# A change to a kernel

A Trainium2 kernel in Tile for eight cores. Each change is traced through the code before it is run; then its result is given, and at the end why.

## The inputs

From the reference program:

~~~python
kernel_name = 'mk_conv_preact_d2_conv_nchw256_r2_5adcac'
_drawn_inputs = setup_float32
def setup_float32(seed: int=0):
    np.random.seed(seed)
    _w = jnp.asarray
    def _rec_inputs():
        import jax
        import jax.numpy as jnp
        _gk = jax.random.key(0)
        x = -0.0003929 + 0.9999 * jax.random.normal(jax.random.fold_in(_gk, 1), (16, 128, 32, 32), jnp.float32)
        return x
    x = _rec_inputs()
    def _L0_conv_setup():
        import jax, jax.numpy as jnp
        import numpy as np
        from jax import lax
        BN_EPS = 1e-05
        key = jax.random.key(0)
        ks = jax.random.split(key, 4)
        B, C1, H, W = (16, 128, 32, 32)
        E, C2, K = (4, 128, 3)
        x = jax.random.normal(ks[0], (B, C1, H, W), dtype=jnp.float32)
        w_route = jax.random.normal(ks[1], (E, C1), dtype=jnp.float32) * 0.02
        b_route = jnp.zeros((E,), dtype=jnp.float32)
        w_experts = jax.random.normal(ks[2], (E, C2, C1, K, K), dtype=jnp.float32) * 0.02
        bn_gamma = jnp.ones((C2,), dtype=jnp.float32)
        bn_beta = jnp.zeros((C2,), dtype=jnp.float32)
        bn_mean = jnp.zeros((C2,), dtype=jnp.float32)
        bn_var = jnp.ones((C2,), dtype=jnp.float32)
        return {'x': x, 'w_route': w_route, 'b_route': b_route, 'w_experts': w_experts, 'bn_gamma': bn_gamma, 'bn_beta': bn_beta, 'bn_mean': bn_mean, 'bn_var': bn_var}
    _L0_conv_all = _L0_conv_setup()
    _L0_conv_in = {k: v for k, v in _L0_conv_all.items() if k in ('w_route', 'b_route', 'w_experts', 'bn_gamma', 'bn_beta', 'bn_mean', 'bn_var')}
    del _L0_conv_all
    def _L1_conv_setup():
        import jax, jax.numpy as jnp
        import numpy as np
        key = jax.random.key(0)
        kx, kw = jax.random.split(key)
        x = jax.random.normal(kx, (32, 128, 56, 56), dtype=jnp.float32)
        W = jax.random.normal(kw, (128, 128, 3, 3), dtype=jnp.float32)
        return {'x': x, 'W': W}
    _L1_conv_all = _L1_conv_setup()
    _L1_conv_in = {k: v for k, v in _L1_conv_all.items() if k in ('W',)}
    del _L1_conv_all
    return {'x': x, 'L0_conv_w_route': _L0_conv_in['w_route'], 'L0_conv_b_route': _L0_conv_in['b_route'], 'L0_conv_w_experts': _L0_conv_in['w_experts'], 'L0_conv_bn_gamma': _L0_conv_in['bn_gamma'], 'L0_conv_bn_beta': _L0_conv_in['bn_beta'], 'L0_conv_bn_mean': _L0_conv_in['bn_mean'], 'L0_conv_bn_var': _L0_conv_in['bn_var'], 'L1_conv_W': _L1_conv_in['W']}
def setup_float32(seed=0):
    import zlib
    import numpy as np
    out = dict(_drawn_inputs(seed))
    spreads = {'L0_conv_b_route': (0.0, 0.381),
     'L0_conv_bn_gamma': (1.0, 0.2),
     'L0_conv_bn_beta': (0.0, 0.1),
     'L0_conv_bn_mean': (0.0, 0.1),
     'L0_conv_bn_var': (1.0, 0.2)}
    factors = {'L0_conv_w_route': 52.774}
    for name, (base, spread) in spreads.items():
        noise = np.random.default_rng([zlib.crc32(name.encode()), seed]).standard_normal(out[name].shape)
        drawn = base * np.exp(spread * noise) if base else spread * noise
        out[name] = jnp.asarray(drawn.astype(out[name].dtype))
    for name, factor in factors.items():
        out[name] = (out[name] * factor).astype(out[name].dtype)
    return out
def setup_inputs():
    return {k: jnp.asarray(v).astype(jnp.bfloat16) for k, v in setup_float32(0).items()}
~~~

## The kernel

This version passes the check below.

~~~python
from concourse import bass, mybir
from concourse.replica_groups import get_dma_mask_from_physical, logical_to_physical_core_id
BF = mybir.dt.bfloat16
F32 = mybir.dt.float32
ALU = mybir.AluOpType
ACTF = mybir.ActivationFunctionType
ENG = mybir.EngineType
TAPS = [4, 3, 5, 1, 0, 2, 7, 6, 8]
HW = 1024
def input_shard_spec():
    return {"x": (("core_a", "core_b", "hbm"), None, None, None)}
def kernel(tc, ins, outs):
    nc = tc.nc
    out = outs[0]
    x = ins["x"].rearrange("b c h w -> b c (h w)")
    w_exp = ins["L0_conv_w_experts"].rearrange("e co ci kh kw -> co e (ci kh kw)")
    w2d = ins["L1_conv_W"].rearrange("co ci kh kw -> co (ci kh kw)")
    outr = out.rearrange("(r s) c h w -> s c r (h w)", s=2)
    QP = 256
    NPC = HW // QP
    pieces = [(s, q) for s in range(2) for q in range(NPC)]
    with tc.sbuf_pool(name="sb", bufs=1) as pool, tc.psum_pool(name="pp", bufs=1) as pp:
        xt = [pool.tile([128, HW], BF, name=f"xt{s}") for s in range(2)]
        x1 = [pool.tile([128, HW], BF, name=f"x1_{s}") for s in range(2)]
        h = [pool.tile([128, 32, 32], BF, name=f"h{s}") for s in range(2)]
        h2 = [pool.tile([128, 32, 32], BF, name=f"h2_{s}") for s in range(2)]
        wch = [pool.tile([128, 4, 288], BF, name=f"wch{g}") for g in range(4)]
        wT = [pool.tile([128, 9, 128], BF, name=f"wT{g}") for g in range(4)]
        wmix = [pool.tile([128, 9, 128], BF, name=f"wmix{s}") for s in range(2)]
        w2s = pool.tile([128, 1152], BF, name="w2s")
        w2T = pool.tile([128, 9, 128], BF, name="w2T")
        wr = pool.tile([4, 128], BF, name="wr")
        prm = pool.tile([4, 128], BF, name="prm")
        bcol = pool.tile([4, 1], BF, name="bcol")
        ob = [pool.tile([128, HW], BF, name=f"ob{s}") for s in range(2)]
        recvn = [pool.tile([128, 3, QP], BF, name=f"recvn{p}") for p in range(len(pieces))]
        recvf = [pool.tile([128, 4, QP], BF, name=f"recvf{p}") for p in range(len(pieces))]
        def f1(name):
            return pool.tile([128, 1], F32, name=name)
        with tc.collective(replica_groups=[list(range(8))], shared_outs=[t[:] for t in recvn + recvf], sems=13) as cc, \
                tc.manual_schedule(engines={ENG.PE, ENG.Activation, ENG.DVE, ENG.Pool, ENG.SP}):
            for hh in range(2):
                nc.sync.dma_start(out=xt[0][:, hh * 512:(hh + 1) * 512], in_=x[0][:, hh * 512:(hh + 1) * 512])
            for g in range(4):
                nc.sync.dma_start(out=wch[g][:], in_=w_exp[:, :, 288 * g:288 * (g + 1)])
                if g == 0:
                    nc.sync.dma_start(out=wr[:], in_=ins["L0_conv_w_route"][:, :])
                if g == 1:
                    nc.sync.dma_start(out=bcol[:], in_=ins["L0_conv_b_route"][:, None])
            for i, k in enumerate(("gamma", "beta", "mean", "var")):
                nc.sync.dma_start(out=prm[i:i + 1, :], in_=ins[f"L0_conv_bn_{k}"][None, :])
            nc.sync.dma_start(out=xt[1][:], in_=x[1])
            nc.sync.dma_start(out=w2s[:], in_=w2d)
            junk = pool.tile([128, 256], BF, name="junk")
            nc.vector.memset(junk[:], 0.0)
            eps = f1("eps")
            nc.vector.memset(eps[:], 1e-5)
            nhalf = f1("nhalf")
            nc.vector.memset(nhalf[:], -0.5)
            ident = pool.tile([128, 128], BF, name="ident")
            nc.gpsimd.memset(ident[:], 0.0)
            nc.gpsimd.affine_select(out=ident[:], in_=ident[:], compare_op=ALU.not_equal, fill=1.0, base=0, pattern=[[-1, 128]], channel_multiplier=1)
            gmat = pool.tile([128, 32, 4], F32, name="gmat")
            nc.gpsimd.memset(gmat[:], 1.0 / 4)
            nc.gpsimd.affine_select(out=gmat[:], in_=gmat[:], compare_op=ALU.is_ge, fill=0.0, base=0, pattern=[[-4, 32], [0, 4]], channel_multiplier=1)
            nc.gpsimd.affine_select(out=gmat[:], in_=gmat[:], compare_op=ALU.is_ge, fill=0.0, base=3, pattern=[[4, 32], [0, 4]], channel_multiplier=-1)
            G = gmat[:].rearrange("p a b -> p (a b)")
            gmat16 = pool.tile([128, 128], BF, name="gmat16")
            nc.gpsimd.tensor_copy(gmat16[:], G)
            rep = pool.tile([4, 4, 32], BF, name="rep")
            nc.gpsimd.memset(rep[:], 0.0)
            nc.gpsimd.affine_select(out=rep[:], in_=rep[:], compare_op=ALU.not_equal, fill=1.0, base=0, pattern=[[-1, 4], [0, 32]], channel_multiplier=1)
            repm = rep[:].rearrange("p a b -> p (a b)")
            warm = f1("warm")
            nc.scalar.activation(out=warm[:], in_=eps[:], func=ACTF.Silu)
            mask1 = pool.tile([128, 32], F32, name="mask1")
            nc.vector.tensor_reduce(out=mask1[:], in_=ident[:].rearrange("p (e j) -> p j e", e=4), axis=mybir.AxisListType.X, op=ALU.add)
            mask = pool.tile([128, 32], F32, name="mask")
            nc.vector.tensor_scalar(out=mask[:], in0=mask1[:], scalar1=0.5, scalar2=0.0, op0=ALU.mult, op1=ALU.add)
            def big(name, dt=F32):
                return pp.tile([128, 512 if dt is F32 else 1024], dt, name=name, tag="mm", bufs=7)
            wps = big("wps")
            for _ in range(15):
                nc.tensor.matmul(wps[:, 0:256], junk[:, 0:128], junk[:], start=True, stop=True)
            sm = pp.tile([128, 512], F32, name="sm", tag="sm")
            GP, ZZ = 0, 8
            class GN:
                def __init__(self, name, col, split=False):
                    self.name, self.col, self.split = name, col, split
                    self.gp = sm[:, col:col + 2]
                def aggr(self, st):
                    self.mv = pool.tile([128, 2], F32, name=f"mv_{self.name}")
                    nc.vector.bn_aggr(out=self.mv[:], in_=st[:].rearrange("p a b -> p (a b)"))
                    mv = self.mv
                    nc.vector.scalar_tensor_tensor(out=mv[:, 1:2], in0=mv[:, 0:1], scalar=mv[:, 0:1], in1=mv[:, 1:2], op0=ALU.mult, op1=ALU.add)
                    if self.split:
                        self.hl = pool.tile([128, 4], BF, name=f"hl_{self.name}")
                        nc.vector.tensor_copy(self.hl[:, 0:2], mv[:])
                        nc.vector.tensor_tensor(out=self.hl[:, 2:4], in0=mv[:], in1=self.hl[:, 0:2], op=ALU.subtract)
                def group(self):
                    if self.split:
                        nc.tensor.matmul(self.gp, gmat16[:], self.hl[:, 0:2], start=True, stop=False)
                        nc.tensor.matmul(self.gp, gmat16[:], self.hl[:, 2:4], start=False, stop=True)
                        return
                    nc.tensor.matmul(self.gp, G, self.mv[:], start=True, stop=True)
                def var(self):
                    gp = self.gp
                    nv = f1(f"nv_{self.name}")
                    nc.vector.tensor_scalar(out=nv[:], in0=gp[:, 0:1], scalar1=gp[:, 0:1], scalar2=gp[:, 1:2], op0=ALU.mult, op1=ALU.subtract)
                    self.v = f1(f"v_{self.name}")
                    nc.vector.scalar_tensor_tensor(out=self.v[:], in0=nv[:], scalar=0.0, in1=eps[:], op0=ALU.min, op1=ALU.subtract, reverse1=True)
                    self.gs = pool.tile([128, 2], F32, name=f"gs_{self.name}")
                    nc.vector.tensor_copy(self.gs[:], gp)
                def rsqrt(self):
                    self.rs = f1(f"rs_{self.name}")
                    nc.gpsimd.tensor_tensor(out=self.rs[:], in0=self.v[:], in1=nhalf[:], op=ALU.pow)
                def absrsqrt(self):
                    gp = self.gp
                    nv = f1(f"nv_{self.name}")
                    nc.vector.tensor_scalar(out=nv[:], in0=gp[:, 0:1], scalar1=gp[:, 0:1], scalar2=gp[:, 1:2], op0=ALU.mult, op1=ALU.subtract)
                    self.gs = pool.tile([128, 2], F32, name=f"gs_{self.name}")
                    nc.vector.tensor_copy(self.gs[:], gp)
                    self.rs = f1(f"rs_{self.name}")
                    nc.scalar.activation(out=self.rs[:], in_=nv[:], func=ACTF.Abs_reciprocal_sqrt, scale=-1.0, bias=eps[:])
                def norm(self, dst, src, lo, hi, eng=nc.vector):
                    eng.tensor_scalar(out=dst[:].rearrange("p a b -> p (a b)")[:, lo:hi], in0=src[:, lo:hi], scalar1=self.gs[:, 0:1], scalar2=self.rs[:], op0=ALU.subtract, op1=ALU.mult)
            ga = [GN("a0", GP), GN("a1", GP + 2, True)]
            gb = [GN("b0", GP + 4, True), GN("b1", GP + 6)]
            st1 = [pool.tile([128, 2, 6], F32, name=f"st1_{s}") for s in range(2)]
            st2 = [pool.tile([128, 5, 6], F32, name=f"st2_{s}") for s in range(2)]
            xn = [pool.tile([128, 1], BF, name=f"xn{s}") for s in range(2)]
            th = [f1("th0"), f1("th1")]
            ms = [pool.tile([128, 32], BF, name=f"ms{s}") for s in range(2)]
            wrep = pool.tile([128, 128], BF, name="wrep")
            bh = f1("bh")
            xm = [f1("xm0"), f1("xm1")]
            nmr = [f1("nmr0"), f1("nmr1")]
            def stat1(s, hh):
                nc.vector.bn_stats(out=st1[s][:, hh, :], in_=xt[s][:, hh * 512:(hh + 1) * 512])
            def centred(s):
                nc.vector.tensor_tensor(out=xm[s][:], in0=ga[s].mv[:, 0:1], in1=ga[s].gs[:, 0:1], op=ALU.subtract)
            def pooled(s):
                nc.vector.tensor_tensor(out=xn[s][:], in0=xm[s][:], in1=ga[s].rs[:], op=ALU.mult)
            def zdot(s):
                nc.tensor.matmul(sm[:, ZZ + s:ZZ + s + 1], wrep[:], xn[s][:], start=True, stop=True)
            def gate(s):
                nc.scalar.activation(out=th[s][:], in_=sm[:, ZZ + s:ZZ + s + 1], func=ACTF.Tanh, scale=0.5, bias=bh[:])
            def shift(s):
                nc.vector.scalar_tensor_tensor(out=nmr[s][:], in0=ga[s].gs[:, 0:1], scalar=-1.0, in1=ga[s].rs[:], op0=ALU.mult, op1=ALU.mult)
            def gate_mask(s):
                nc.vector.scalar_tensor_tensor(out=ms[s][:], in0=mask[:], scalar=th[s][:], in1=mask[:], op0=ALU.mult, op1=ALU.add)
            def wtr(g, tg):
                wv = wch[g][:].rearrange("p e (ci t) -> p t e ci", t=9)
                tp = big("tp", BF)
                for k in range(3):
                    nc.tensor.transpose(tp[:, k * 128:(k + 1) * 128], wv[:, TAPS[3 * tg + k]], ident[:])
                return tp
            def wcp(g, tg, tp, eng):
                dst = wT[g][:, 3 * tg:3 * tg + 3, :].rearrange("p a b -> p (a b)")
                if eng == "v":
                    nc.vector.tensor_copy(dst, tp[:, 0:384])
                else:
                    nc.scalar.copy(dst, tp[:, 0:384])
            def mix(s, t0, n, eng):
                mp = big("mp")
                for g in range(4):
                    nc.tensor.matmul(mp[32 * g:32 * g + 32, 0:128 * n], ms[s][:], wT[g][:, t0:t0 + n, :].rearrange("p a b -> p (a b)"), start=True, stop=True, tile_position=(0, 32 * g))
                dst = wmix[s][:, t0:t0 + n, :].rearrange("p a b -> p (a b)")
                if eng == "v":
                    nc.vector.tensor_copy(dst, mp[:, 0:128 * n])
                else:
                    nc.scalar.copy(dst, mp[:, 0:128 * n])
            def conv(src, wt, r0, r1, hook=None, res=None, ps=None, taps=range(9)):
                ps = big("ps") if ps is None else ps
                pv = ps[:, 0:(r1 - r0) * 32].rearrange("p (a b) -> p a b", b=32)
                for i in taps:
                    t = TAPS[i]
                    dy, dx = t // 3 - 1, t % 3 - 1
                    a, b = max(r0, -dy), min(r1, 32 - dy)
                    c, d = max(0, -dx), min(32, 32 - dx)
                    nc.tensor.matmul(pv[:, a - r0:b - r0, c:d], wt[:, i, :], src[:, a + dy:b + dy, c + dx:d + dx], start=(i == 0), stop=(i == 8 and res is None))
                    if hook and hook[0] == i:
                        hook[1]()
                if res is not None:
                    nc.tensor.matmul(ps[:, 0:(r1 - r0) * 32], ident[:], res, start=False, stop=True)
                return ps
            psum1, sil = {}, {}
            rows1 = [[(0, 8), (8, 16), (16, 24), (24, 28), (28, 32)], [(0, 8), (8, 16), (16, 20), (20, 24), (24, 28), (28, 32)]]
            def span1(s, i):
                r0, r1 = rows1[s][i]
                return r0 * 32, r1 * 32
            def pe1(s, i, hook=None, taps=range(9)):
                psum1[s, i] = conv(h[s], wmix[s], *rows1[s][i], hook, ps=psum1.get((s, i)), taps=taps)
            def act1(s, i):
                lo, hi = span1(s, i)
                sil[s, i] = pool.tile([128, QP], BF, name="sl", tag="sl", bufs=4)
                nc.scalar.activation(out=sil[s, i][:, 0:hi - lo], in_=psum1[s, i][:, 0:hi - lo], func=ACTF.Silu, bias=bb[:], scale=inv[:], accum_out=sq5[:, 0:1] if (s, i) == LAST else None)
            def add1(s, i):
                lo, hi = span1(s, i)
                nc.vector.tensor_tensor(out=x1[s][:, lo:hi], in0=xt[s][:, lo:hi], in1=sil[s, i][:, 0:hi - lo], op=ALU.add)
            def bn1(s, i):
                lo, hi = span1(s, i)
                nc.vector.bn_stats(out=st2[s][:, i, :], in_=x1[s][:, lo:hi])
            sq5 = pool.tile([128, 2], F32, name="sq5")
            xs5 = f1("xs5")
            sqj = pool.tile([128, 128], BF, name="sqj")
            gma = pool.tile([128, 128], BF, name="gma")
            gmb = pool.tile([128, 128], F32, name="gmb")
            LAST = (1, len(rows1[1]) - 1)
            def group_weights():
                nc.gpsimd.tensor_scalar(out=gma[:], in0=G, scalar1=(HW - 128) / HW, scalar2=0.0, op0=ALU.mult, op1=ALU.add)
                nc.gpsimd.tensor_scalar(out=gmb[:], in0=G, scalar1=1.0 / HW, scalar2=0.0, op0=ALU.mult, op1=ALU.add)
            def last_x():
                nc.vector.tensor_reduce(out=xs5[:], in_=xt[1][:, HW - 128:HW], axis=mybir.AxisListType.X, op=ALU.add)
            def last_squares():
                xl = x1[1][:, HW - 128:HW]
                nc.vector.scalar_tensor_tensor(out=sqj[:], in0=xl, scalar=1.0, in1=xl, op0=ALU.mult, op1=ALU.mult, accum_out=sq5[:, 1:2])
            def rest_aggr():
                gb[1].mv = pool.tile([128, 2], F32, name="mv_b1")
                nc.vector.bn_aggr(out=gb[1].mv[:], in_=st2[1][:].rearrange("p a b -> p (a b)"))
            def rest_split():
                mv = gb[1].mv
                mq = pool.tile([128, 2], F32, name="mq_b1")
                nc.vector.scalar_tensor_tensor(out=mq[:, 1:2], in0=mv[:, 0:1], scalar=mv[:, 0:1], in1=mv[:, 1:2], op0=ALU.mult, op1=ALU.add)
                nc.vector.scalar_tensor_tensor(out=mq[:, 0:1], in0=xs5[:], scalar=1.0 / (HW - 128), in1=mv[:, 0:1], op0=ALU.mult, op1=ALU.add)
                gb[1].hl = pool.tile([128, 4], BF, name="hl_b1")
                nc.vector.tensor_copy(gb[1].hl[:, 0:2], mq[:])
                nc.vector.tensor_tensor(out=gb[1].hl[:, 2:4], in0=mq[:], in1=gb[1].hl[:, 0:2], op=ALU.subtract)
            def rest_group():
                nc.tensor.matmul(gb[1].gp, gma[:], gb[1].hl[:, 0:2], start=True, stop=False)
                nc.tensor.matmul(gb[1].gp, gma[:], gb[1].hl[:, 2:4], start=False, stop=False)
            def last_group():
                nc.tensor.matmul(gb[1].gp, gmb[:], sq5[:], start=False, stop=True)
            def pe2(s, q, hook=None, res=None):
                psum1[2 + s, q] = conv(h2[s], w2T, q * 8, q * 8 + 8, hook, res)
            def add2(s, q):
                lo, hi = q * QP, (q + 1) * QP
                nc.vector.tensor_tensor(out=ob[s][:, lo:hi], in0=psum1[2 + s, q][:, 0:QP], in1=x1[s][:, lo:hi], op=ALU.add)
            def copy2(s, q):
                nc.scalar.copy(ob[s][:, q * QP:(q + 1) * QP], psum1[2 + s, q][:, 0:QP])
            tps = {}
            def tr(g, tg):
                tps[g, tg] = wtr(g, tg)
            def cp(g, tg, eng):
                wcp(g, tg, tps[g, tg], eng)
            w2v = w2s[:].rearrange("p (ci t) -> p t ci", t=9)
            w2tp = []
            def w2tr(tg):
                tp = big("tp", BF)
                for k in range(3):
                    nc.tensor.transpose(tp[:, k * 128:(k + 1) * 128], w2v[:, TAPS[3 * tg + k]], ident[:])
                w2tp.append(tp)
            def w2sign(tg):
                nc.scalar.activation(out=w2T[:, 3 * tg:3 * tg + 3, :].rearrange("p a b -> p (a b)"), in_=w2tp[tg][:, 0:384], func=ACTF.Sign)
            stat1(0, 0)
            stat1(0, 1)
            ga[0].aggr(st1[0])
            tr(0, 0)
            aux = big("aux")
            nc.tensor.matmul(aux[:, 0:128], wr[:], repm, start=True, stop=True)
            ga[0].group()
            cp(0, 0, "a")
            nc.scalar.copy(wrep[:], aux[:, 0:128])
            ga[0].var()
            ga[0].rsqrt()
            centred(0)
            tr(0, 1)
            cp(0, 1, "v")
            tr(1, 0)
            cp(1, 0, "a")
            pooled(0)
            ga[0].norm(h[0], xt[0], 0, 288, nc.gpsimd)
            tr(1, 1)
            nc.tensor.matmul(aux[:, 128:129], repm, bcol[:], start=True, stop=True)
            nc.scalar.mul(bh[:], aux[:, 128:129], 0.5)
            tr(2, 0)
            cp(2, 0, "a")
            tr(0, 2)
            tr(2, 1)
            cp(1, 1, "v")
            zdot(0)
            gate(0)
            cp(2, 1, "v")
            gate_mask(0)
            tr(1, 2)
            cp(0, 2, "a")
            tr(3, 0)
            nc.vector.tensor_copy(wT[3][:, 0, :], tps[3, 0][:, 0:128])
            nc.vector.tensor_copy(wT[3][:, 1:3, :].rearrange("p a b -> p (a b)"), tps[3, 0][:, 128:384])
            tr(3, 1)
            cp(3, 1, "a")
            cp(1, 2, "v")
            tr(2, 2)
            tr(3, 2)
            mix(0, 0, 1, "v")
            mix(0, 1, 2, "a")
            mix(0, 3, 3, "a")
            cp(2, 2, "a")
            ga[0].norm(h[0], xt[0], 288, 576)
            cp(3, 2, "v")
            pps = big("pps")
            nc.tensor.matmul(pps[:, 0:4], prm[:], ident[0:4, 0:4], start=True, stop=True)
            pf = pool.tile([128, 4], F32, name="pf")
            nc.vector.tensor_copy(pf[:], pps[:, 0:4])
            shift(0)
            stat1(1, 0)
            nc.scalar.activation(out=h[0][:].rearrange("p a b -> p (a b)")[:, 576:1024], in_=xt[0][:, 576:1024], func=ACTF.Identity, bias=nmr[0][:], scale=ga[0].rs[:])
            pe1(0, 0, taps=range(0, 3))
            pe1(0, 1, taps=range(0, 3))
            mix(0, 6, 3, "a")
            stat1(1, 1)
            pe1(0, 0, taps=range(3, 6))
            pe1(0, 1, taps=range(3, 6))
            pe1(0, 0, taps=range(6, 9))
            ga[1].aggr(st1[1])
            pe1(0, 1, (8, ga[1].group), taps=range(6, 9))
            iv, inv, bm, bb = f1("iv"), f1("inv"), f1("bm"), f1("bb")
            ve = f1("ve")
            nc.gpsimd.tensor_scalar(out=ve[:], in0=pf[:, 3:4], scalar1=1e-5, scalar2=1.0, op0=ALU.add, op1=ALU.mult)
            nc.gpsimd.tensor_tensor(out=iv[:], in0=ve[:], in1=nhalf[:], op=ALU.pow)
            nc.gpsimd.tensor_tensor(out=inv[:], in0=iv[:], in1=pf[:, 0:1], op=ALU.mult)
            nc.gpsimd.tensor_tensor(out=bm[:], in0=inv[:], in1=pf[:, 2:3], op=ALU.mult)
            nc.gpsimd.tensor_tensor(out=bb[:], in0=pf[:, 1:2], in1=bm[:], op=ALU.subtract)
            group_weights()
            act1(0, 0)
            pe1(0, 2)
            ga[1].var()
            ga[1].rsqrt()
            centred(1)
            add1(0, 0)
            act1(0, 1)
            bn1(0, 0)
            pooled(1)
            ga[1].norm(h[1], xt[1], 0, 288, nc.gpsimd)
            ga[1].norm(h[1], xt[1], 288, 576, nc.gpsimd)
            ga[1].norm(h[1], xt[1], 576, 800, nc.gpsimd)
            add1(0, 1)
            bn1(0, 1)
            pe1(0, 3, (6, lambda: zdot(1)))
            pe1(0, 4)
            act1(0, 2)
            gate(1)
            gate_mask(1)
            add1(0, 2)
            act1(0, 3)
            bn1(0, 2)
            add1(0, 3)
            bn1(0, 3)
            act1(0, 4)
            w2tr(0)
            mix(1, 0, 1, "a")
            mix(1, 1, 2, "a")
            mix(1, 3, 3, "a")
            mix(1, 6, 3, "a")
            add1(0, 4)
            bn1(0, 4)
            gb[0].aggr(st2[0])
            w2tr(1)
            w2tr(2)
            pe1(1, 0)
            w2sign(0)
            w2sign(1)
            w2sign(2)
            act1(1, 0)
            pe1(1, 1, (0, gb[0].group))
            gb[0].var()
            gb[0].rsqrt()
            ga[1].norm(h[1], xt[1], 800, 1024, nc.gpsimd)
            add1(1, 0)
            gb[0].norm(h2[0], x1[0], 0, 320)
            bn1(1, 0)
            act1(1, 1)
            add1(1, 1)
            pe1(1, 2)
            gb[0].norm(h2[0], x1[0], 320, 1024)
            bn1(1, 1)
            act1(1, 2)
            pe2(0, 0)
            add1(1, 2)
            bn1(1, 2)
            add2(0, 0)
            last_x()
            for i in range(3, 5):
                pe1(1, i)
                act1(1, i)
                add1(1, i)
                bn1(1, i)
            pe2(0, 1)
            rest_aggr()
            add2(0, 1)
            rest_split()
            pe1(1, 5)
            act1(1, 5)
            add1(1, 5)
            last_squares()
            warm2 = f1("warm2")
            nc.scalar.activation(out=warm2[:], in_=eps[:], func=ACTF.Abs_reciprocal_sqrt)
            pe2(0, 2, (6, rest_group))
            add2(0, 2)
            pe2(0, 3, (0, last_group), x1[0][:, 3 * QP:4 * QP])
            gb[1].absrsqrt()
            gb[1].norm(h2[1], x1[1], 0, 320)
            copy2(0, 3)
            gb[1].norm(h2[1], x1[1], 320, 1024)
            for q in range(NPC):
                pe2(1, q)
                add2(1, q)
            near, far = range(1, 4), range(4, 8)
            order = "n0 f0|n1|f1|n2|f2|n3|f3|n4|f4|n5|f5|n6 f6|n7 f7"
            groups = [[(int(k[1]), k[0]) for k in g.split()] for g in order.split("|")]
            sem_of = {k: cc.sems[i] for i, g in enumerate(groups) for k in g}
            dest = {"n": recvn, "f": recvf}
            for arm in tc.SwitchCoreId([ENG.Pool, ENG.SP], n=128):
                rank = arm.logical % 8
                base = arm.logical - rank
                p0 = logical_to_physical_core_id(base)
                if rank != 0:
                    mask_e = get_dma_mask_from_physical(int(arm) % 128, p0)
                    side = "n" if rank in near else "f"
                    for p in range(len(pieces)):
                        cc.remote_dma(dest[side][p][:, rank - (1 if side == "n" else 4), :], ob[p // NPC][:, p % NPC * QP:(p % NPC + 1) * QP], remote_sem=sem_of[p, side], pid=p0 % 8, routing_id=arm.pa.rid, dma_engine_mask=mask_e)
                else:
                    incs = {}
                    for side, ranks in (("n", near), ("f", far)):
                        incs[side] = sum(bin(get_dma_mask_from_physical(logical_to_physical_core_id(base + r), p0)).count("1") for r in ranks)
                    cc.wait_entry_barrier(synchronizes=[])
                    def own(s, q0, q1):
                        nc.sync.dma_start(out=outr[s, :, 0, q0 * QP:q1 * QP], in_=ob[s][:, q0 * QP:q1 * QP])
                    owns = {0: (0, 0, 1), 3: (0, 1, 2), 5: (0, 2, 3), 7: (0, 3, 4), 9: (1, 0, 1), 12: (1, 1, 3)}
                    for i, g in enumerate(groups):
                        if i in owns:
                            own(*owns[i])
                        cc.wait_inc(cc.sems[i], sum(incs[side] for _, side in g), acquire=[dest[side][p][:] for p, side in g])
                        for p, side in g:
                            s, q = pieces[p]
                            r0, r1 = (1, 4) if side == "n" else (4, 8)
                            nc.sync.dma_start(out=outr[s, :, r0:r1, q * QP:(q + 1) * QP], in_=dest[side][p][:])
                    own(1, 3, 4)
~~~

## The check

Each version is built for the chip and then run in the instruction-level simulator with its race detector on. The run must end, and the outputs must be finite and agree with the reference within bounds. A version can fail by a data race, a semaphore race, a deadlock, NaN or inf, wrong values, a read of memory that it has not written, or a refusal by the build. The simulator fills memory that was never written with NaN and refuses most reads of bytes that still belong to an earlier tile. Tile gives a tile its slot at its first write; tiles of one tag take their slots in the order in which the code first writes them, while other ready work may be reordered; a deadlock over slots is found when the kernel is built. The race detector takes semaphore waits and drains, with what follows from them, as order. Queue order serves between TensorE's matmuls and transposes, except in the row-tile case below; on another engine it does not order a compute instruction's write after an earlier compute instruction's read, whatever the distance. It also counts as data races, when nothing orders them, two engines on one PSUM bank and 32-partition quadrant, reads included; two matmuls from different row tiles of one tiling mode into one bank and quadrant; and two Pool instructions in which different Q7 cores both read or both write the same 16 partitions, the cores being counted from each operand's start partition. A wait on an engine's compute instruction covers its earlier compute instructions. Most reads of SBUF or PSUM bytes last written under another tensor's name are refused, padding included.

## Change 1, to the kernel above

~~~diff
--- before.py
+++ after.py
@@ -8,7 +8,8 @@
 TAPS = [4, 3, 5, 1, 0, 2, 7, 6, 8]
 HW = 1024
 def input_shard_spec():
-    return {"x": (("core_a", "core_b", "hbm"), None, None, None)}
+    rows = (("core_a", "core_b", "hbm"), None, None, None)
+    return {"x": rows, "L1_conv_W": rows}
 def kernel(tc, ins, outs):
     nc = tc.nc
     out = outs[0]
@@ -27,8 +28,10 @@
         wch = [pool.tile([128, 4, 288], BF, name=f"wch{g}") for g in range(4)]
         wT = [pool.tile([128, 9, 128], BF, name=f"wT{g}") for g in range(4)]
         wmix = [pool.tile([128, 9, 128], BF, name=f"wmix{s}") for s in range(2)]
-        w2s = pool.tile([128, 1152], BF, name="w2s")
-        w2T = pool.tile([128, 9, 128], BF, name="w2T")
+        w2s = pool.tile([16, 1152], BF, name="w2s")
+        w2mine = pool.tile([128, 144], BF, name="w2mine")
+        w2all = pool.tile([128, 8, 144], BF, name="w2all")
+        w2T = w2all[:].rearrange("p r (t c) -> p t r c", t=9)
         wr = pool.tile([4, 128], BF, name="wr")
         prm = pool.tile([4, 128], BF, name="prm")
         bcol = pool.tile([4, 1], BF, name="bcol")
@@ -37,7 +40,7 @@
         recvf = [pool.tile([128, 4, QP], BF, name=f"recvf{p}") for p in range(len(pieces))]
         def f1(name):
             return pool.tile([128, 1], F32, name=name)
-        with tc.collective(replica_groups=[list(range(8))], shared_outs=[t[:] for t in recvn + recvf], sems=13) as cc, \
+        with tc.collective(replica_groups=[list(range(8))], shared_outs=[t[:] for t in recvn + recvf + [w2all]], sems=14) as cc, \
                 tc.manual_schedule(engines={ENG.PE, ENG.Activation, ENG.DVE, ENG.Pool, ENG.SP}):
             for hh in range(2):
                 nc.sync.dma_start(out=xt[0][:, hh * 512:(hh + 1) * 512], in_=x[0][:, hh * 512:(hh + 1) * 512])
@@ -49,8 +52,8 @@
                     nc.sync.dma_start(out=bcol[:], in_=ins["L0_conv_b_route"][:, None])
             for i, k in enumerate(("gamma", "beta", "mean", "var")):
                 nc.sync.dma_start(out=prm[i:i + 1, :], in_=ins[f"L0_conv_bn_{k}"][None, :])
+            nc.sync.dma_start(out=w2s[:], in_=w2d)
             nc.sync.dma_start(out=xt[1][:], in_=x[1])
-            nc.sync.dma_start(out=w2s[:], in_=w2d)
             junk = pool.tile([128, 256], BF, name="junk")
             nc.vector.memset(junk[:], 0.0)
             eps = f1("eps")
@@ -244,14 +247,13 @@
             def cp(g, tg, eng):
                 wcp(g, tg, tps[g, tg], eng)
             w2v = w2s[:].rearrange("p (ci t) -> p t ci", t=9)
-            w2tp = []
-            def w2tr(tg):
+            def share_w2():
                 tp = big("tp", BF)
-                for k in range(3):
-                    nc.tensor.transpose(tp[:, k * 128:(k + 1) * 128], w2v[:, TAPS[3 * tg + k]], ident[:])
-                w2tp.append(tp)
-            def w2sign(tg):
-                nc.scalar.activation(out=w2T[:, 3 * tg:3 * tg + 3, :].rearrange("p a b -> p (a b)"), in_=w2tp[tg][:, 0:384], func=ACTF.Sign)
+                for k in range(9):
+                    nc.tensor.transpose(tp[:, k * 16:(k + 1) * 16], w2v[:, TAPS[k]], ident[0:16, 0:16])
+                nc.scalar.activation(out=w2mine[:], in_=tp[:, 0:144], func=ACTF.Sign)
+                inc = cc.remote_dma_broadcast_einops(w2all[:], w2mine[:], remote_sem=cc.sems[13], repeat="R p f -> S p R f")
+                cc.wait_inc(cc.sems[13], inc, acquire=[w2all[:]])
             stat1(0, 0)
             stat1(0, 1)
             ga[0].aggr(st1[0])
@@ -309,6 +311,7 @@
             pe1(0, 1, taps=range(0, 3))
             mix(0, 6, 3, "a")
             stat1(1, 1)
+            share_w2()
             pe1(0, 0, taps=range(3, 6))
             pe1(0, 1, taps=range(3, 6))
             pe1(0, 0, taps=range(6, 9))
@@ -347,7 +350,6 @@
             add1(0, 3)
             bn1(0, 3)
             act1(0, 4)
-            w2tr(0)
             mix(1, 0, 1, "a")
             mix(1, 1, 2, "a")
             mix(1, 3, 3, "a")
@@ -355,12 +357,7 @@
             add1(0, 4)
             bn1(0, 4)
             gb[0].aggr(st2[0])
-            w2tr(1)
-            w2tr(2)
             pe1(1, 0)
-            w2sign(0)
-            w2sign(1)
-            w2sign(2)
             act1(1, 0)
             pe1(1, 1, (0, gb[0].group))
             gb[0].var()
~~~

### Trace

1. Hunks in order.
 - `input_shard_spec`: `L1_conv_W` is split on dim 0, giving 16 rows per core.
 - Tiles: `w2s` becomes [16,1152]; `w2mine` [128,144] and `w2all` [128,8,144] are new; `w2T` becomes a view of `w2all`.
 - Collective: `w2all` joins `shared_outs`, and `sems` goes from 13 to 14.
 - Loads: `w2s` is loaded before `xt[1]`.
 - `w2tr` and `w2sign` become `share_w2`: nine transposes into one `mm` tile, one Sign, one broadcast, one wait on `cc.sems[13]`.
 - `share_w2()` is called after `stat1(1, 1)`; three `w2tr` and three `w2sign` calls go.

2. Sharding. W is (128,128,3,3), so eight cores hold 16 output channels each. `w2d` is then [16,1152] and `w2s` matches it. Does slice r belong to rank r? The spec tuple is the one `x` uses, and the output places rank r's two images at `(r s)`, with `rank = arm.logical % 8`. The same ordering thus gives rank r the channels 16r to 16r+15. The broadcast must number its R axis by that rank; the group is `list(range(8))`, the natural order.

3. Transposes. `w2v[:, TAPS[k]]` is [16,128] with step 9, `ident[0:16, 0:16]` is a 16x16 identity, and the output is [128,16] in bf16. k=0 writes columns 0-15 from tap 4, k=4 columns 64-79 from tap 0, k=8 columns 128-143 from tap 8. Each starts on a multiple of 32 bytes and has even length, so the paired two-byte writes that the Trainium skill's PSUM page describes land in place. Each transpose clears the bank's bits, but nothing accumulates there. All nine start at partition 0, so they share one row tile and queue order serves. Columns 0-143 are all written before Sign reads `tp[:, 0:144]`. This closes.

4. Who writes `ident` and `w2s` first? `ident` is finished by Pool and already feeds `tr(0, 0)`. `w2s` is loaded whole by its DMA, and the tracked dependence holds PE. `xt[1]` now follows `w2s` on SP; its readers depend on the tile and not on position.

5. Slots of tag `mm`, seven buffers. At `share_w2` the open tiles are `ps` for (0,0) and (0,1). Earlier tiles are `pps`, with its copy to `pf` already written, and the `mp` of `mix(0, 6, 3, "a")`, whose ACT copy precedes. `aux` was last read by `nc.scalar.mul(bh[:] ...)`. The new tile is released by Sign, which on ACT comes after that mix copy and before `act1(0, 0)`. Can Sign wait for something behind it? It waits for nine transposes, which wait for `w2s` and for a slot. Slot holders before it need only earlier work, apart from the two `ps` tiles, which leave five slots free. No cycle. Removing three later tiles only lowers pressure.

6. Open groups. `ps` (0,0) and (0,1) have taps 0-2 accumulated when the transposes run. Do the transposes clear their bits? They go to another tile, and each tile fills a 2 KiB bank (1024 bf16), so those bits stay. No other engine touches the new bank except ACT after PE, by dependence.

7. Layout. `w2mine` column k*16+c holds sign of W for tap `TAPS[k]`, channel c. The pattern `"R p f -> S p R f"` puts rank R's [128,144] into `w2all[:, R, :]` on every S. The view `"p r (t c) -> p t r c"` with t=9 gives c=16; `w2T[:, i, :]` is [128,8,16] with steps 144 and 1. Column r*16+c is channel 16r+c. First i=0: offsets 0-15, 144-159, up to 1008-1023. Middle i=4: from 64. Last i=8: 128-143 up to 1136-1151, inside 1152. Partition is input channel, as `conv` needs. Values match the former `w2T`.

8. Is a stationary operand with two free dims legal? `conv` passes `wt[:, i, :]` straight in. The Trainium skill on SBUF says an operand is a start address and step/count pairs per dim, with partition from dim 0, so [144,8],[1,16] fits. The passing `wtr` hands `transpose` a [128,4,32] operand with steps 288 and 9, so multi-dim 128-column operands occur; whether a shape check in `matmul` differs is not printed. Free size is 128, matching the 128 output partitions.

9. Semaphores. `order` has 13 groups, so `sem_of` uses sems 0 to 12, and index 13 of 14 is only the broadcast's. The count waited for is `inc`, returned by the broadcast. One use and one wait: no other increment can meet it. Before its completion no reader passes, since `acquire=[w2all[:]]` marks the bytes, and the first reader is `pe2(0, 0)`, far later.

10. Can the cores block each other? Every core's send depends on its own `w2s`, transposes and Sign, all before its wait. Whichever queue holds the wait, Pool's later `ve` work or SP's later output DMAs follow it, and none of them feeds the send. `ga[0].norm(..., nc.gpsimd)` precedes. So every core sends, and every wait is met.

11. Entry barrier. A remote write must not reach a core that has not entered. No explicit barrier precedes the broadcast. In the existing arms the nonzero ranks call `cc.remote_dma` with no explicit barrier, and only rank 0, which sends nothing, calls `cc.wait_entry_barrier(synchronizes=[])`. That indicates sends include the barrier. Does rank 0's second wait then hang or get refused? The helper's body is left out; repeated `remote_dma` calls in one arm show that a barrier already taken is not fatal there. The explicit call after a broadcast stays unproven.

12. Reuse. `w2all` is a `bufs=1` tile written only by the broadcast, so no earlier local access conflicts. `w2mine` is written once and read by the send. The growth is small: `w2s` and `w2all` have 2304 bytes per partition, `w2mine` 288. The removed `w2sign` calls carried no other wait: `act1(1, 0)` depends on `psum1` itself.

13. Weighing. Layout, slots, counts and order close. The riskiest new access is PE's read of `w2all` after eight remote writes, closed by `cc.wait_inc(cc.sems[13], inc, acquire=[w2all[:]])`. What remains is the helper's handling of the entry barrier and the split stationary operand, neither shown to fail. The forecast is a pass.

Verdict before the run: it passes the check (chance of passing: 76 in 100).

### Result

The version was refused by the build.

~~~text
AssertionError: matmul: the stationary operand (lhsT) lowers to [[1152, 128], [144, 8], [1, 16]], which must be a [K, M] pattern with exactly one free dimension (got 3 dims including the partition dim); slice or rearrange lhsT so its free dims merge (the compiler back end: "RHS AP can only have one free dimension")
~~~

## Trying a fix

The build refuses a stationary operand that lowers to [[1152, 128], [144, 8], [1, 16]]: 128 partitions and two free dims where one is allowed. Step 8 asked about this operand and left it open. `w2T` is a view of `w2all`, whose row holds eight blocks of 144 with the taps inside. `conv` passes `wt[:, i, :]` from `pe2`, so the 128 output channels of a tap lie in eight runs of 16 elements, and 144 is not 16, so they cannot merge. The line `w2T = w2all[:].rearrange(...)` set this off. A repair has to supply each tap as 128 columns in one free dimension, as adjacent columns do. A local copy in tap-major order does so and leaves the accepted broadcast and its count alone; it fits where the `w2sign` calls stood, before `pe2(0, 0)`.

~~~diff
--- before.py
+++ after.py
@@ -32,5 +32,5 @@
         w2mine = pool.tile([128, 144], BF, name="w2mine")
         w2all = pool.tile([128, 8, 144], BF, name="w2all")
-        w2T = w2all[:].rearrange("p r (t c) -> p t r c", t=9)
+        w2T = pool.tile([128, 9, 128], BF, name="w2T")
         wr = pool.tile([4, 128], BF, name="wr")
         prm = pool.tile([4, 128], BF, name="prm")
@@ -359,4 +359,5 @@
             gb[0].aggr(st2[0])
             pe1(1, 0)
+            nc.scalar.copy(w2T[:].rearrange("p t (r c) -> p t r c", r=8), w2all[:].rearrange("p r (t c) -> p t r c", t=9))
             act1(1, 0)
             pe1(1, 1, (0, gb[0].group))
~~~

Each `w2T[:, i, :]` is now 128 adjacent elements, one free dim. The copy reads `w2all` after the declared count, and `pe2` follows by dependence on `w2T`. ACT may wait there for the peers, but every send needs only work placed earlier, so no cycle arises. The new tile takes 2304 bytes per partition. The open risks are the copy's three free dims and rank 0's explicit entry barrier after a broadcast, which the first refusal may have hidden. Chance of passing: 77 in 100.

The patched version passed the check.

The run confirms that a contiguous `w2T` is accepted as lhsT and that the three-free-dim copy and rank 0's entry barrier pass the check; the patched version was not run on a chip. The patch cures the fault for the check. It gives up the direct view, and `act1(1, 0)` now queues on ACT behind a copy that needs the peers' data. The copy could also stand later, anywhere before `pe2(0, 0)`.

## Why change 1 failed

Two free dims with counts above 1 merge only if the outer step equals the inner count times the inner step; the view's 16 × 1 falls short of its outer step. The rule that lhsT must keep exactly one free dimension comes from the message. Before the change, `w2T` was a [128, 9, 128] tile of its own, so `w2T[:, i, :]` was one run of consecutive elements for every tap.

On a chip. The build refuses this version, so no program exists and nothing reaches a chip.

The trace in hindsight. Step 8 met the fault, leaned the wrong way and did not settle it. It took the general step/count form of an operand as permission, then cited `wtr` as proof that "multi-dim 128-column operands occur". There the steps are 288 and 9 with 32 inner elements, and 32 × 9 = 288, so that view merges into one free dim of 128 at step 9. The same product on the new view shows that it cannot merge. Step 8 saw that a shape check in `matmul` was unsettled, and step 13 still listed the split stationary operand as open, yet it forecast a pass because nothing had shown the operand to fail.

Step 10 also reasons about a queue that "holds the wait". By default `cc.wait_inc` executes nothing; later accesses to `w2all` wait for the count.

Step 11's doubt about the entry barrier was no fault shown by any run: the patched version keeps the same broadcast and the same `cc.wait_entry_barrier` call.

To carry over. When a change gives the stationary operand of a matmul without a DoubleRow `perf_mode` several free dims, by a rearrange or a slice, take each neighbouring pair with counts above 1, multiply inner count by inner step and compare with the outer step: unless they are equal for every pair, the operand keeps more than one free dimension and this build refuses it. Apply the same product to any existing operand cited as precedent.
